# A change to a kernel

A Trainium2 kernel in raw Bass. Each change is traced through the code before it is run; then its result is given, and at the end why.

## The inputs

From the reference program:

~~~python
kernel_name = 'mk_adj_resnorm_d2_adj_r2_a623fd'
_drawn_inputs = setup_inputs
def setup_inputs(seed: int=0):
    np.random.seed(seed)
    _w = jnp.asarray
    def _rec_inputs():
        import jax
        import jax.numpy as jnp
        _gk = jax.random.key(seed)
        x = -0.000929 + 1 * jax.random.normal(jax.random.fold_in(_gk, 1), (8192, 64), jnp.float32)
        _a = jax.random.bernoulli(jax.random.fold_in(_gk, 2), 0.000488281, (8192, 8192))
        _a = jnp.logical_or(_a, jnp.swapaxes(_a, -1, -2))
        _a = jnp.logical_or(_a, jnp.eye(8192, dtype=bool))
        _af = _a.astype(jnp.float32)
        adj = _af
        return (x, adj)
    x, adj = _rec_inputs()
    def _L0_gnn_setup():
        import jax, jax.numpy as jnp
        import numpy as np
        N, D_IN, D_OUT = (8192, 64, 64)
        AVG_DEG = 32.0
        L2_EPS = 1e-12
        key = jax.random.key(seed)
        kx, ka, kw, kb = jax.random.split(key, 4)
        X = jax.random.normal(kx, (N, D_IN), dtype=jnp.float32)
        adj = (jax.random.uniform(ka, (N, N)) < AVG_DEG / N).astype(jnp.float32)
        bound = 1.0 / np.sqrt(2 * D_IN)
        W = jax.random.uniform(kw, (2 * D_IN, D_OUT), dtype=jnp.float32, minval=-bound, maxval=bound)
        b = jax.random.uniform(kb, (D_OUT,), dtype=jnp.float32, minval=-bound, maxval=bound)
        return {'X': X, 'adj': adj, 'W': W, 'b': b}
    _L0_gnn_all = _L0_gnn_setup()
    _L0_gnn_in = {k: v for k, v in _L0_gnn_all.items() if k in ('W', 'b')}
    del _L0_gnn_all
    def _L1_gnn_setup():
        import jax, jax.numpy as jnp
        import numpy as np
        N = 8192
        F = 64
        O = 64
        key = jax.random.key(seed)
        k1, k2, k3 = jax.random.split(key, 3)
        features = jax.random.normal(k1, (N, F), dtype=jnp.float32)
        adj = jax.random.uniform(k2, (N, N), dtype=jnp.float32)
        W = jax.random.normal(k3, (O, 2 * F), dtype=jnp.float32)
        return {'features': features, 'adj': adj, 'W': W}
    _L1_gnn_all = _L1_gnn_setup()
    _L1_gnn_in = {k: v for k, v in _L1_gnn_all.items() if k in ('W',)}
    del _L1_gnn_all
    return {'x': x, 'adj': adj, 'L0_gnn_W': _L0_gnn_in['W'], 'L0_gnn_b': _L0_gnn_in['b'], 'L1_gnn_W': _L1_gnn_in['W']}
def setup_inputs(seed=0):
    import zlib
    import numpy as np
    out = dict(_drawn_inputs(seed))
    spreads = {}
    factors = {'L0_gnn_b': 2.874}
    for name, (base, spread) in spreads.items():
        noise = np.random.default_rng([zlib.crc32(name.encode()), seed]).standard_normal(out[name].shape)
        drawn = base * np.exp(spread * noise) if base else spread * noise
        out[name] = jnp.asarray(drawn.astype(out[name].dtype))
    for name, factor in factors.items():
        out[name] = (out[name] * factor).astype(out[name].dtype)
    return out
~~~

## The kernel

This version passes the check below. Parts that the changes do not touch are left out, as marked.

~~~python
from contextlib import ExitStack
import concourse.bass as bass
from concourse import mybir
F32 = mybir.dt.float32
F16 = mybir.dt.float16
BF16 = mybir.dt.bfloat16
FP8 = mybir.dt.float8e4
U8 = mybir.dt.uint8
U16 = mybir.dt.uint16
U32 = mybir.dt.uint32
I32 = mybir.dt.int32
ALU = mybir.AluOpType
ACT = mybir.ActivationFunctionType
AX_X = mybir.AxisListType.X
N = 8192
F = 64
P = 128
NB = N // P
CH = 2048
NC = N // CH
CB = CH // P
R = 6
BR = 4
NE = NB // BR
# ... lines 25 to 27 left out
W = 8
HP = 2 * F
XW = HP + 1
GW = HP + XW
PK = P // 8
PKW = PK // 4
TG = 8
NV = NB // TG
# ... lines 36 to 45 stand in the diff
    return max(0, START[q] - LAG)
def seg(slot):
    return max(q for q in range(NQ) if START[q] <= slot)
def row_seg(n):
    return seg(min(n + 1, NB - 1))
TAIL = low(NQ - 1)
WIDTH = [W] * (NQ - 1) + [NB - TAIL]
# ... lines 53 to 62 left out
class Links:
    def __init__(self, eng, sem):
        self.eng, self.sem, self.n = eng, sem, 0
    def __call__(self, ins):
        self.n += 1
        ins.then_inc(self.sem, 1)
        self.eng.wait_ge(self.sem, self.n)
class LoopLinks:
    def __init__(self, eng, sem, settle, base):
        self.eng, self.sem, self.settle, self.base, self.n = eng, sem, settle, base, 0
    def __call__(self, ins):
        self.n += 1
        ins.then_inc(self.sem, 1)
# ... lines 76 to 80 left out
    def at(self, base):
        self.base, self.n = base, 0
def gnn_kernel(nc, x, adj, w0, b0, w1, out):
    ctx = ExitStack()
    with ctx:
        def sb(name, shape, dt):
            return ctx.enter_context(nc.sbuf_tensor(name, shape, dt))
        def ps(name, shape, dt):
            return ctx.enter_context(nc.psum_tensor(name, shape, dt))
        def sem(name):
            return ctx.enter_context(nc.semaphore(name))
        a_in = sb("a_in", [P, R, CH], F32)
        e8 = sb("e8", [P, NC, CH], FP8)
        pk = sb("pk", [P, 2, NB * PK], U8)
# ... lines 95 to 108 stand in the diff
        h_sb = sb("h_sb", [P, BR, F], F32)
        h_t = sb("h_t", [F, BR, P], F32)
        s_sb = sb("s_sb", [P, BR, F], F32)
        small = sb("small", [P, 8, BR], F32)
        fvar = sb("fvar", [P, 2, NB], F32)
        bad = sb("bad", [P, 4], F32)
        bad_i = sb("bad_i", [1, 1], I32)
        ident = sb("ident", [P, P], F32)
        id8 = sb("id8", [P, P], FP8)
        pow_f = sb("pow_f", [P, PK], F32)
        pow_bf = sb("pow_bf", [P, PK], BF16)
        ones_f = sb("ones_f", [P, P], F32)
        minus_half = sb("minus_half", [P, TG], F32)
        w0_sb = sb("w0_sb", [P, F], F32)
        w1_raw = sb("w1_raw", [F, P], F32)
# ... lines 124 to 133 stand in the diff
        o_sb = e8[:, :, :].rearrange("p c i -> p (c i)").bitcast(F32).rearrange("p (s k f) -> p s k f", s=4, f=F)
        sqf = t_sb[:, :, :].rearrange("p b i -> p (b i)").bitcast(F32).rearrange("p (s k f) -> p s k f", s=4, f=F)
        p_ps = ps("p_ps", [P, 2, 512], F32)
        s_ps = ps("s_ps", [P, 2, 512], F32)
        u_ps = ps("u_ps", [P, 2, 512], F32)
        c_ps = ps("c_ps", [P, BR, P], F32)
        z_ps = ps("z_ps", [P, BR, P], F32)
        v_ps = [t[:, :, :].rearrange("p a b -> p (a b)").rearrange("p (k f) -> p k f", f=HP)
# ... lines 142 to 147 stand in the diff
        s_const = sem("s_const")
        s_pow = sem("s_pow")
# ... lines 150 to 157 stand in the diff
        s_pk = sem("s_pk")
        s_store = sem("s_store")
        s_t = sem("s_t")
        s_sum = sem("s_sum")
        s_agg = sem("s_agg")
# ... lines 163 to 173 stand in the diff
        s_htps = sem("s_htps")
        s_ht = sem("s_ht")
        s_gps = sem("s_gps")
        s_ghi = sem("s_ghi")
        s_glo = sem("s_glo")
        s_acc = sem("s_acc")
# ... lines 180 to 195 left out
        x_v = x.rearrange("(n p) f -> p n f", p=P)
# ... lines 197 to 199 left out
        def stored(s, row, rows):
            w = WIDTH[s] * PKW
            return store[:, BASE[s] + row * w:BASE[s] + (row + rows) * w]
        def lows(n):
# ... lines 204 to 213 stand in the diff
            "p (s b i) -> p s b i", s=2, i=P)
        GQ = NB // BR
        tf_ps = [p_ps[:, i, :].rearrange("p (b i) -> p b i", i=P) for i in range(2)]
        g_x = sem("g_x")
        g_in = [sem(f"g_in{c}") for c in range(NC)]
# ... lines 219 to 247 left out
        def _(sp):
# ... lines 249 to 260 left out
            def general_sp():
                sp.sem_inc(g_out, 16)
                for q in range(NC):
                    sp.dma_start(g_feat[:, q * CB:(q + 1) * CB, 0:F], x_v[:, q * CB:(q + 1) * CB, :]).then_inc(g_x, 16)
# ... lines 265 to 274 left out
                sp.wait_ge(g_out, 16 * NE + 16)
            if_bad(sp, general_sp)
        @block.tensor
        def _(pe):
            def pack_chunk(n, c):
                pe.wait_ge(s_e, n * NC + c + 1)
                if c % 2 == 0 and n:
                    pe.wait_ge(s_pk, (n - 1) * 2 + c // 2 + 1)
                for b in range(CB):
                    at = ((c % 2) * CB + b) * PK
                    last = nc.tensor.matmul(p_ps[:, c // 2, at:at + PK], e8[:, c, b * P:(b + 1) * P],
                                            pow_bf[:, :], start=True, stop=True)
                last.then_inc(s_pps, 1)
            def sum_quarter(n, i):
                if i % 2 == 0:
                    pe.wait_ge(s_t, n * 2 + i // 2 + 1)
# ... lines 291 to 303 stand in the diff
            def catch_up(n, part):
                q, (r0, r1) = seg(n), piece(n)
# ... lines 306 to 308 left out
                        pe.wait_ge(s_uadd, turn(n))
                half = (r1 - r0 + 1) // 2
# ... lines 311 to 326 stand in the diff
                                            start=True, stop=not bias)
                    if bias:
# ... lines 329 to 341 stand in the diff
            def dense_h(e):
# ... lines 343 to 348 stand in the diff
            def tail_sums(j):
                pe.wait_ge(s_v, j + 1)
                if j >= 3:
                    pe.wait_ge(s_vadd, j - 2)
                at = TAIL + (j // NV) * W
# ... lines 354 to 360 stand in the diff
                    pe.sem_inc(t, 1)
                for layer in range(2):
                    w, bias = ((w0_sb, True), (w1_sb, False))[layer]
                    def transpose_group(n, g):
                        if g % (GQ // NC) == 0:
                            pe.wait_ge(g_in[g * NC // GQ], n * 16 + (layer * NB + 1) * 16)
                        if g >= 2:
                            pe.wait_ge(g_tsb, n * GQ + (layer * NB * GQ + g))
                        for b in range(BR):
                            col = (g * BR + b) * P
                            last = nc.tensor.transpose(tf_ps[g % 2][:, b, :],
                                                       a_in[:, col // CH, col % CH:col % CH + P], ident[:, :])
                        last.then_inc(g_tps, 1)
                    pe.wait_ge(g_ready, layer * NE + 1)
                    with pe.Fori(0, NB) as n:
# ... lines 376 to 378 left out
                        for g in range(GQ):
# ... lines 380 to 382 left out
                            for b in range(BR):
                                last = nc.tensor.matmul(s_ps[:, 0, 0:F + 1], g_t[:, g % 2, b, :],
                                                        g_feat[:, g * BR + b, :],
                                                        start=(g == 0 and b == 0), stop=(g == GQ - 1 and b == BR - 1))
                            last.then_inc(g_use, 1)
                    with pe.Fori(0, NE) as e:
                        b = e + layer * NE
                        pe.wait_ge(g_cat, b + 1)
                        for k in range(BR):
                            last = nc.tensor.transpose(c_ps[:, k, :], cat[:, k, :], ident[:, :])
                        last.then_inc(g_catps, 1)
                        pe.wait_ge(g_catt, b + 1)
# ... lines 395 to 401 stand in the diff
            last.then_inc(s_w1t, 1)
# ... lines 403 to 438 stand in the diff
            pe.wait_ge(s_glo, NE)
            for j in range(NV, 2 * NV):
                tail_sums(j)
                if j == NV + 4:
                    pe.wait_ge(s_bad, 1)
                    nc.tensor.matmul(c_ps[0:1, 0, 0:1], bad[:, 0:1], ones_f[:, 0:1], start=True,
                                     stop=True).then_inc(s_badps, 1)
            if_bad(pe, general_pe)
        @block.scalar
        def _(act):
# ... lines 449 to 454 stand in the diff
                t = n * NC + c
                act.wait_ge(s_in[t % R], 16 * (t // R + 1))
                if t >= 2:
                    act.wait_ge(s_half, t - 1)
                nc.scalar.activation(junk[:, t % 2, :], halves[t % R], ACT.Copy, scale=1.0 / 128,
                                     accum_out=half_sum[:, n, c:c + 1]).then_inc(s_half, 1)
            def take_packed(n, h):
                act.wait_ge(s_pps, n * NC + 2 * h + 2)
                if n >= 2:
                    act.wait_ge(s_t, (n - 2) * 2 + h + 1)
                    act.wait_ge(s_store, n - 1)
                nc.scalar.copy(pk[:, n % 2, h * 512:(h + 1) * 512], p_ps[:, h, :]).then_inc(s_pk, 1)
            def take_sums(n):
                e, k = n // BR, n % BR
                act.wait_ge(s_sum, n * 2 + 2)
                if k == 0 and e >= 2:
# ... lines 471 to 488 stand in the diff
                    act.wait_ge(s_gps, e)
                nc.scalar.copy(h_t[:, :, :].rearrange("p k i -> p (k i)"),
                               c_ps[0:F, :, :].rearrange("p k i -> p (k i)")).then_inc(s_ht, 1)
# ... lines 492 to 501 stand in the diff
                    act.wait_ge(s_fvar, g - 3)
                nc.scalar.activation(sqf[:, g % 4, :, :], acc[:, g * TG:(g + 1) * TG, :], ACT.Square
                                     ).then_inc(s_sq, 1)
            def finish(g):
# ... lines 506 to 508 left out
                for k in range(TG):
                    n = g * TG + k
                    last = nc.scalar.activation(o_sb[:, g % 4, k, :], acc[:, n, :], ACT.Copy,
                                                scale=fvar[:, 1, n:n + 1])
                last.then_inc(s_o, 1)
            def general_act():
                act.sem_inc(g_tsb, 1)
                for layer in range(2):
                    with act.Fori(0, NB) as n:
                        for g in range(GQ):
# ... lines 519 to 523 left out
                            nc.scalar.copy(g_t[:, g % 2, :, :], tf_ps[g % 2]).then_inc(g_tsb, 1)
                    with act.Fori(0, NE) as e:
                        b = e + layer * NE
                        act.wait_ge(g_catps, b + 2)
                        nc.scalar.copy(cat_t[:, :, :], c_ps[:, :, :]).then_inc(g_catt, 1)
                        act.wait_ge(g_zps, b + 1)
                        nc.scalar.activation(r_sb[:, :, :].rearrange("p k i -> p (k i)"), z_flat[:, 0:BR * F],
                                             ACT.Copy if layer else ACT.Relu).then_inc(g_z, 1)
            act.wait_ge(s_w1t, 1)
            nc.scalar.copy(w1_sb[:, :], c_ps[:, 0, 0:F])
            nc.scalar.copy(w2_sb[:, 0:F], c_ps[0:F, 2, 0:F])
            nc.scalar.copy(w2_sb[:, F:2 * F], c_ps[0:F, 1, 0:F]).then_inc(s_w1, 1)
# ... lines 536 to 571 stand in the diff
                if g < NV:
                    squares(g)
# ... lines 574 to 577 left out
        def _(dve):
            link = Links(dve, s_dve)
            bc = lambda t, k: t.unsqueeze(2).to_broadcast([P, k, F])
            dve.wait_ge(s_const, 1)
            link(nc.vector.tensor_copy(pow_f[:, :], ident[:, P - PK:P]))
            for g in range(6, -1, -1):
                link(nc.vector.scalar_tensor_tensor(out=pow_f[:, :], in0=pow_f[:, :], scalar=2.0,
# ... lines 585 to 601 stand in the diff
                link(nc.vector.tensor_reduce(small[0:rows, 0, 0:1], w, AX_X, ALU.add))
                link(nc.vector.tensor_scalar(small[0:rows, 0, 0:1], small[0:rows, 0, 0:1], 1.0 / F, None, ALU.mult))
                link(nc.vector.tensor_tensor(w, w, small[0:rows, 0, 0:1].to_broadcast([rows, F]), ALU.subtract))
            def weights():
# ... lines 606 to 613 left out
                nc.vector.tensor_scalar(w2_sb[:, F:2 * F], w2_sb[:, F:2 * F], 2 * GS / CS, None,
                                        ALU.mult).then_inc(s_w2, 1)
            def compare(n, c):
                t = n * NC + c
                dve.wait_ge(s_in[t % R], 16 * (t // R + 1))
                if t >= NC:
                    dve.wait_ge(s_pps, t - NC + 1)
                nc.vector.tensor_scalar(e8[:, c, :], a_in[:, t % R, :], 1.0, None, ALU.is_equal,
                                        saturate=False).then_inc(s_e, 1)
            def unpack_planes(plane, src):
                for g in range(8):
                    op, by = (ALU.logical_shift_left, 6 - g) if g < 7 else (ALU.logical_shift_right, 1)
                    ins = nc.vector.tensor_scalar(plane(g), src, by, BIT4, op, ALU.bitwise_and)
# ... lines 627 to 643 left out
            def add_piece(n):
                r0, r1 = piece(n)
                dve.wait_ge(s_ups, turn(n) + 1)
                dve.wait_ge(s_acc, (r1 - 1) // BR + 1)
                if turn(n):
                    dve.wait_ge(s_uadd, turn(n))
# ... lines 650 to 656 stand in the diff
                link(nc.vector.tensor_copy(dcol[:, rows], agg[:, par, :, 2 * HP:GW].rearrange("p k o -> p (k o)")))
# ... lines 658 to 667 stand in the diff
                                                         accum_out=small[:, 1, k:k + 1])
                link(ins)
                nc.vector.tensor_scalar(small[:, 1, :], small[:, 1, :], 1e-24, None, ALU.max).then_inc(s_var, 1)
            def residual(e):
# ... lines 672 to 678 stand in the diff
                for k in range(BR):
                    ins = nc.vector.scalar_tensor_tensor(out=q_sb[:, k, :], in0=y_sb[:, k, :],
                                                         scalar=small[:, 4, k:k + 1], in1=y_sb[:, k, :],
                                                         op0=ALU.subtract, op1=ALU.mult,
                                                         accum_out=small[:, 5, k:k + 1])
                link(ins)
                nc.vector.tensor_scalar(small[:, 5, :], small[:, 5, :], 1.0 / F, EPS, ALU.mult,
                                        ALU.add).then_inc(s_var, 1)
            def normalise(e):
                dve.wait_ge(s_root, e * 2 + 2)
                if e:
                    dve.wait_ge(s_htps, e)
                for k in range(BR):
                    ins = nc.vector.tensor_scalar(h_sb[:, k, :], y_sb[:, k, :], small[:, 4, k:k + 1],
                                                  small[:, 6, k:k + 1], ALU.subtract, ALU.mult)
                ins.then_inc(s_hn, 1)
            def low_part(e):
                rows = slice(e * BR, (e + 1) * BR)
                dve.wait_ge(s_ghi, e + 1)
                nc.vector.tensor_tensor(g_lo[:, rows, :], z_ps[:, :, 0:F], g_hi[:, rows, :],
                                        ALU.subtract).then_inc(s_glo, 1)
            def begin_acc(e):
                par = e % 2
                known = [k for k in range(BR) if lows(e * BR + k)]
                if known:
                    ks = slice(known[0], BR)
                    link(nc.vector.tensor_tensor(s_sb[:, ks, :], agg[:, par, ks, 0:F], agg[:, par, ks, F:HP], ALU.add))
                for k in range(BR):
                    n = e * BR + k
                    if k in known:
                        ins = nc.vector.scalar_tensor_tensor(out=acc[:, n, :], in0=z_ps[:, k, F:2 * F],
                                                             scalar=dcol[:, n:n + 1], in1=s_sb[:, k, :],
                                                             op0=ALU.mult, op1=ALU.add)
                    else:
                        ins = nc.vector.tensor_scalar(acc[:, n, :], z_ps[:, k, F:2 * F], dcol[:, n:n + 1], None,
                                                      ALU.mult)
                ins.then_inc(s_acc, 1)
            def unpack_tail(j):
                g, i = j % NV, j // NV
                if j >= VR:
                    dve.wait_ge(s_vps, j - VR + 1)
                dst = v_sb[:, j % VR, :, :].rearrange("p b i -> p (b i)").bitcast(U32).rearrange(
                    "p (r b w) -> p r b w", r=TG, w=P // 4)
                src = stored(NQ - 1, g * TG, TG).rearrange("p (r b w) -> p r b w", r=TG, w=PKW)
                unpack_planes(lambda t: dst[:, :, :, t * PKW:(t + 1) * PKW],
                              src[:, :, i * W:(i + 1) * W, :]).then_inc(s_v, 1)
            def add_tail(j):
                dve.wait_ge(s_vps, j + 1)
                if j >= NV:
                    dve.wait_ge(s_vadd, j)
                rows = acc[:, (j % NV) * TG:(j % NV + 1) * TG, :]
                link(nc.vector.tensor_tensor(rows, v_ps[j % 3][:, :, 0:F], rows, ALU.add))
                nc.vector.tensor_tensor(rows, v_ps[j % 3][:, :, F:HP], rows, ALU.add).then_inc(s_vadd, 1)
            def variance(g):
                rows = slice(g * TG, (g + 1) * TG)
                dve.wait_ge(s_sq, g + 1)
                link(nc.vector.tensor_reduce(fvar[:, 1, rows], sqf[:, g % 4, :, :], AX_X, ALU.add))
                nc.vector.scalar_tensor_tensor(out=fvar[:, 1, rows], in0=fvar[:, 1, rows], scalar=1.0 / F,
                                               in1=fvar[:, 0, rows], op0=ALU.mult, op1=ALU.add).then_inc(s_fvar, 1)
            def verdict():
                dve.wait_ge(s_half, NB * NC)
                tmp = u_sb[:, :, :].rearrange("p b i -> p (b i)").bitcast(F32)
                r_hs, sums, want = tmp[:, 0:NB * NC], tmp[:, NB * NC:NB * NC + NB], tmp[:, NB * NC + NB:NB * NC + 2 * NB]
                link(nc.vector.tensor_scalar(r_hs, hs_flat, ROUND, None, ALU.add))
                link(nc.vector.tensor_scalar(r_hs, r_hs, ROUND, None, ALU.subtract))
                link(nc.vector.tensor_tensor(r_hs, r_hs, hs_flat, ALU.not_equal))
                link(nc.vector.tensor_reduce(bad[:, 0:1], r_hs, AX_X, ALU.max))
                link(nc.vector.tensor_reduce(sums, half_sum[:, :, :], AX_X, ALU.add))
                link(nc.vector.tensor_scalar(want, dcol[:, :], 1.0 / CS, -1.0, ALU.mult, ALU.add))
# ... lines 748 to 755 stand in the diff
                link(nc.vector.tensor_reduce(sums[:, 0:1], bad[:, :], AX_X, ALU.max))
                nc.vector.tensor_copy(bad[:, 0:1], sums[:, 0:1]).then_inc(s_bad, 1)
# ... lines 758 to 796 stand in the diff
            unpack(NB - 1, 1)
            dve.wait_ge(s_half, NB * NC)
            dve.wait_ge(s_e, NB * NC)
# ... lines 800 to 822 stand in the diff
            unpack_tail(9)
            dve.wait_ge(s_acc, NE)
            add_tail(7)
            link(nc.vector.tensor_scalar(fvar[:, 0, :], dcol[:, :], 2 * GS / CS, None, ALU.mult))
# ... lines 827 to 839 left out
            nc.vector.tensor_copy(bad_i[0:1, 0:1], c_ps[0:1, 0, 0:1]).then_inc(s_flag, 1)
            def general_dve():
# ... lines 842 to 857 left out
                def variances(y):
                    gl(nc.vector.tensor_tensor(q_sb[:, :, :], y, y, ALU.mult))
                    gl(nc.vector.tensor_reduce(sm[:, 6, :], q_sb[:, :, :], AX_X, ALU.add))
                    nc.vector.tensor_scalar(sm[:, 6, :], sm[:, 6, :], 1.0 / F, EPS, ALU.mult,
                                            ALU.add).then_inc(g_var, 1)
                dve.sem_inc(g_took, 1)
                dve.wait_ge(g_x, 16 * NC)
                nc.vector.memset(g_feat[:, :, F:F + 1], 1.0).then_inc(g_ready, 1)
                for layer in range(2):
                    with dve.Fori(0, NB) as n:
# ... lines 868 to 870 left out
                        nc.vector.tensor_copy(g_agg[:, bass.ds(n, 1), :].rearrange("p a f -> p (a f)"),
                                              s_ps[:, 0, 0:F + 1]).then_inc(g_took, 1)
                    dve.wait_ge(g_took, (layer + 1) * NB + 1)
                    with dve.Fori(0, NE) as e:
# ... lines 875 to 886 left out
                        else:
                            nc.vector.tensor_tensor(cat[:, :, F:2 * F], total,
                                                    bc(rdeg2[:, bass.ds(e * BR, BR)], BR),
                                                    ALU.mult).then_inc(g_cat, 1)
                        dve.wait_ge(g_z, b + 1)
                        if layer == 0:
# ... lines 893 to 903 left out
                            nc.vector.tensor_tensor(feat, y_sb[:, :, :], bc(sm[:, 7, :], BR),
                                                    ALU.mult).then_inc(g_ready, 1)
                        else:
# ... lines 907 to 909 left out
                            dve.wait_ge(g_root, e + (2 * NE + 1))
                            nc.vector.tensor_tensor(o_sb[:, 0, 0:BR, :], y_sb[:, :, :], bc(sm[:, 7, :], BR),
                                                    ALU.mult).then_inc(g_o, 1)
# ... lines 913 to 916 left out
        def _(pool):
            link = Links(pool, s_pool)
            link(nc.gpsimd.memset(ident[:, :], 0.0))
            nc.gpsimd.memset(ones_f[:, :], 1.0)
            link(nc.gpsimd.memset(minus_half[:, :], -0.5))
# ... lines 922 to 928 stand in the diff
                nc.gpsimd.tensor_tensor(small[:, dst, :], small[:, src, :], minus_half[:, 0:BR],
                                        ALU.pow).then_inc(s_root, 1)
            def keep(n):
                pool.wait_ge(s_pk, n * 2 + 2)
                for s in range(row_seg(n), NQ):
                    at = low(s) * PKW
                    ins = nc.gpsimd.tensor_copy(stored(s, n, 1), pk_w[:, n % 2, at:at + WIDTH[s] * PKW])
                ins.then_inc(s_store, 1)
            def final_root(g):
                pool.wait_ge(s_fvar, g + 1)
                rows = slice(g * TG, (g + 1) * TG)
                nc.gpsimd.tensor_tensor(fvar[:, 1, rows], fvar[:, 1, rows], minus_half[:, :],
                                        ALU.pow).then_inc(s_froot, 1)
            def general_pool():
# ... lines 943 to 947 left out
                with pool.Fori(0, NE) as e:
                    g_root_step(0, e * 2 + 1)
                    g_root_step(1, e * 2 + 2)
                with pool.Fori(0, NE) as e:
                    g_root_step(1, e + (2 * NE + 1))
# ... lines 953 to 963 stand in the diff
            for g in range(NV):
                final_root(g)
# ... lines 966 to 981 left out
~~~

## The check

Each version is built for the chip and then run in the instruction-level simulator with its race detector on. The run must end, and the outputs must be finite and agree with the reference within bounds. A version can fail by a data race, a semaphore race, a deadlock, NaN or inf, wrong values, a read of memory that it has not written, or a refusal by the build. The simulator fills memory that was never written with NaN and refuses most reads of bytes that still belong to an earlier tile.

## Change 1, to the kernel above

~~~diff
--- before.py
+++ after.py
@@ -36,10 +36,10 @@
 VR = 6
 BIT4 = 0x40404040
 EPS = 1e-5
-XS = 2.0 ** 11
+YS = 2.0 ** 11
 GS = 2.0 ** 7
-CS = 2 * XS
-XSQ_MAX, XSQ_MIN = 1000.0, 2.0 ** -14
+CS = 2 * YS
+YSQ_MAX, YSQ_MIN = 1000.0 * YS * YS, 2.0 ** -14 * YS * YS
 W_MAX = 7.9
 ROUND = 8388608.0
 def low(q):
@@ -95,14 +95,15 @@
         t_sb = sb("t_sb", [P, NB, P], FP8)
         store = sb("store", [P, BASE[NQ]], U32)
         u_sb = sb("u_sb", [P, PIECE * W, P], FP8)
-        xh = sb("xh", [P, NB, GW + 1], F16)
-        xl = sb("xl", [P, NB, 2 * F], F32)
+        yg = sb("yg", [P, NB, GW + 1], F16)
+        x_sb = sb("x_sb", [P, NB, F], F32)
+        acc = sb("acc", [P, NB, F], F32)
         agg = sb("agg", [P, 2, BR, GW], F32)
         half_sum = sb("half_sum", [P, NB, NC], F32)
         junk = sb("junk", [P, 2, CH], U8)
         dcol = sb("dcol", [P, NB], F32)
-        xsq = sb("xsq", [P, NB], F32)
-        cat_t = sb("cat_t", [P, BR, P], F32)
+        ysq = sb("ysq", [P, NB], F32)
+        z_sb = sb("z_sb", [P, BR, F], F32)
         r_sb = sb("r_sb", [P, BR, F], F32)
         y_sb = sb("y_sb", [P, BR, F], F32)
         q_sb = sb("q_sb", [P, BR, F], F32)
@@ -124,10 +125,9 @@
         w1_sb = sb("w1_sb", [P, F], F32)
         w2_sb = sb("w2_sb", [F, 2 * F], F32)
         b0_sb = sb("b0_sb", [1, F], F32)
-        x_in = xl[:, :, 0:F]
-        acc = xl[:, :, F:2 * F]
-        g_hi, g_lo = (xh[:, :, i * F:(i + 1) * F] for i in range(2))
-        x_hi, x_lo = (xh[:, :, HP + i * F:HP + (i + 1) * F] for i in range(2))
+        wy_sb = sb("wy_sb", [F + 1, 2 * F], F32)
+        g_hi, g_lo = (yg[:, :, i * F:(i + 1) * F] for i in range(2))
+        y_hi, y_lo = (yg[:, :, HP + i * F:HP + (i + 1) * F] for i in range(2))
         scratch = store[:, BASE[NQ] - CB * F:BASE[NQ]].bitcast(F32).rearrange("p (b f) -> p b f", f=F)
         v_sb = a_in[:, :, :].rearrange("p c i -> p (c i)").bitcast(FP8).rearrange(
             "p (s b i) -> p s b i", s=VR, i=P)
@@ -142,6 +142,9 @@
                 for t in (u_ps, p_ps, s_ps)]
         u_rows = v_ps[0]
         z_flat = z_ps[:, :, :].rearrange("p k i -> p (k i)")
+        u_banks = u_ps[:, :, :].rearrange("p a (k i) -> p a k i", i=P)
+        xt_ps = [c_ps[:, :, :], u_banks[:, 0, :, :]]
+        y_ps = [z_ps[:, :, :], u_banks[:, 1, :, :]]
         s_in = [sem(f"s_in{i}") for i in range(R)]
         s_x = [sem(f"s_x{q}") for q in range(NC)]
         s_w = sem("s_w")
@@ -150,8 +153,12 @@
         s_w1t = sem("s_w1t")
         s_w1 = sem("s_w1")
         s_w2 = sem("s_w2")
-        s_xhi = sem("s_xhi")
-        s_xlo = sem("s_xlo")
+        s_wy = sem("s_wy")
+        s_xtps = sem("s_xtps")
+        s_xt = sem("s_xt")
+        s_yps = sem("s_yps")
+        s_yhi = sem("s_yhi")
+        s_ylo = sem("s_ylo")
         s_e = sem("s_e")
         s_half = sem("s_half")
         s_pps = sem("s_pps")
@@ -163,11 +170,6 @@
         s_u = sem("s_u")
         s_ups = sem("s_ups")
         s_uadd = sem("s_uadd")
-        s_mean = sem("s_mean")
-        s_catps = sem("s_catps")
-        s_catt = sem("s_catt")
-        s_zps = sem("s_zps")
-        s_r = sem("s_r")
         s_var = sem("s_var")
         s_root = sem("s_root")
         s_hn = sem("s_hn")
@@ -204,10 +206,11 @@
             return low(row_seg(n))
         agg_flat = agg[:, :, :, :].rearrange("p a k f -> p (a k f)")
         hs_flat = half_sum[:, :, :].rearrange("p n c -> p (n c)")
-        cat = agg_flat[:, 0:BR * 2 * F].rearrange("p (k f) -> p k f", f=2 * F)
+        x_t = agg_flat[0:F + 1, 0:2 * BR * P].rearrange("p (s k i) -> p s k i", s=2, i=P)
+        cat, cat_t = (agg_flat[:, i * BR * P:(i + 1) * BR * P].rearrange("p (k f) -> p k f", f=P) for i in range(2))
         nsum = s_sb
         degp1, rdeg2 = (hs_flat[:, i * NB:(i + 1) * NB] for i in range(2))
-        g_small = agg_flat[:, BR * 2 * F:BR * 2 * F + 8 * BR].rearrange("p (s k) -> p s k", k=BR)
+        g_small = agg_flat[:, 2 * BR * P:2 * BR * P + 8 * BR].rearrange("p (s k) -> p s k", k=BR)
         g_feat = store[:, 0:NB * (F + 1)].bitcast(F32).rearrange("p (n f) -> p n f", f=F + 1)
         g_agg = store[:, NB * (F + 1):2 * NB * (F + 1)].bitcast(F32).rearrange("p (n f) -> p n f", f=F + 1)
         g_t = store[:, 2 * NB * (F + 1):2 * NB * (F + 1) + 2 * BR * P].bitcast(F32).rearrange(
@@ -291,13 +294,13 @@
                 if i == 0 and n >= 2:
                     pe.wait_ge(s_agg, n - 1)
                 if n == 0:
-                    pe.wait_ge(s_xlo, i + 1)
+                    pe.wait_ge(s_ylo, (i + 1) * NE // NC)
                 for b in range(i * CB, (i + 1) * CB):
                     at = 0 if b < lows(n) else HP
-                    last = nc.tensor.matmul(s_ps[:, n % 2, at:GW], t_sb[:, b, :], xh[:, b, at:GW],
+                    last = nc.tensor.matmul(s_ps[:, n % 2, at:GW], t_sb[:, b, :], yg[:, b, at:GW],
                                             start=(b == 0), stop=False)
                 if i == 3:
-                    last = nc.tensor.matmul(s_ps[:, n % 2, HP:GW], id8[:, :], xh[:, n, HP:GW],
+                    last = nc.tensor.matmul(s_ps[:, n % 2, HP:GW], id8[:, :], yg[:, n, HP:GW],
                                             start=False, stop=True)
                 if i % 2:
                     last.then_inc(s_sum, 1)
@@ -311,16 +314,24 @@
                 for r in (range(half), range(half, r1 - r0))[part]:
                     for b in range(W):
                         last = nc.tensor.matmul(u_rows[:, r, :], u_sb[:, r * W + b, :],
-                                                xh[:, low(q - 1) + b, 0:HP], start=(b == 0), stop=(b == W - 1))
+                                                yg[:, low(q - 1) + b, 0:HP], start=(b == 0), stop=(b == W - 1))
                     if r == r1 - r0 - 1:
                         last.then_inc(s_ups, 1)
-            def transpose_cat(e):
-                pe.wait_ge(s_mean, e + 1)
-                if e:
-                    pe.wait_ge(s_ht, e)
-                for k in range(BR):
-                    last = nc.tensor.transpose(c_ps[:, k, :], xl[:, e * BR + k, :], ident[:, :])
-                last.then_inc(s_catps, 1)
+            def transpose_x(g):
+                pe.wait_ge(s_x[g * NC // NE], 16)
+                if g >= 2:
+                    pe.wait_ge(s_xt, g - 1)
+                for k in range(BR):
+                    last = nc.tensor.transpose(xt_ps[g % 2][0:F, k, :], x_sb[:, g * BR + k, :], ident[:, :])
+                last.then_inc(s_xtps, 1)
+            def dense_x(g):
+                pe.wait_ge(s_xt, g + 1)
+                if g >= 2:
+                    pe.wait_ge(s_ylo, g - 1)
+                for k in range(BR):
+                    last = nc.tensor.matmul(y_ps[g % 2][:, k, :], x_t[:, g % 2, k, :], wy_sb[:, :],
+                                            start=True, stop=True)
+                last.then_inc(s_yps, 1)
             def dense_products(src, w, bias):
                 for k in range(BR):
                     last = nc.tensor.matmul(z_flat[:, k * F:(k + 1) * F], src[:, k, :], w[:, :],
@@ -329,13 +340,10 @@
                         last = nc.tensor.matmul(z_flat[:, k * F:(k + 1) * F], ones_f[0:1, :], b0_sb[0:1, :],
                                                 start=False, stop=True)
                 return last
-            def dense(e):
-                pe.wait_ge(s_catt, e + 1)
-                if e:
-                    pe.wait_ge(s_acc, e)
-                dense_products(cat_t, w0_sb, True).then_inc(s_zps, 1)
             def transpose_h(e):
                 pe.wait_ge(s_hn, e + 1)
+                if e:
+                    pe.wait_ge(s_ht, e)
                 for k in range(BR):
                     last = nc.tensor.transpose(c_ps[0:F, k, :], h_sb[:, k, :], ident[:, :])
                 last.then_inc(s_htps, 1)
@@ -343,6 +351,8 @@
                 pe.wait_ge(s_ht, e + 1)
                 if e == 0:
                     pe.wait_ge(s_w2, 1)
+                else:
+                    pe.wait_ge(s_acc, e)
                 for k in range(BR):
                     last = nc.tensor.matmul(z_ps[:, k, :], h_t[:, k, :], w2_sb[:, :], start=True, stop=True)
                 last.then_inc(s_gps, 1)
@@ -354,7 +364,7 @@
                 for r in range(TG):
                     for b in range(W):
                         last = nc.tensor.matmul(v_ps[j % 3][:, r, :], v_sb[:, j % VR, r * W + b, :],
-                                                xh[:, at + b, 0:HP], start=(b == 0), stop=(b == W - 1))
+                                                yg[:, at + b, 0:HP], start=(b == 0), stop=(b == W - 1))
                 last.then_inc(s_vps, 1)
             def general_pe():
                 for t in (g_tps, g_use, g_catps):
@@ -395,7 +405,8 @@
                         dense_products(cat_t, w, bias).then_inc(g_zps, 1)
             pe.wait_ge(s_const, 1)
             pe.wait_ge(s_pow, 1)
-            pe.wait_ge(s_w, 48)
+            pe.wait_ge(s_w, 96)
+            pe.wait_ge(s_wy, 1)
             nc.tensor.transpose(c_ps[:, 0, 0:F], w1_raw[:, :], ident[0:F, 0:F])
             for i in range(2):
                 last = nc.tensor.transpose(c_ps[0:F, 1 + i, 0:F], w1_raw[:, i * F:(i + 1) * F], ident[0:F, 0:F])
@@ -403,36 +414,37 @@
             pe.wait_ge(s_w1, 1)
             for n in range(NB):
                 e, k = n // BR - 1, n % BR
-                if e >= 0 and k == 2:
-                    dense(e)
+                if e >= 0 and k == 3:
+                    dense_h(e)
                 for c in range(NC):
                     pack_chunk(n, c)
-                    if e >= 0 and (k, c) == (1, 3):
-                        transpose_cat(e)
+                    if n == 1:
+                        for g in range(c * NE // NC, (c + 1) * NE // NC):
+                            if g == 0:
+                                transpose_x(0)
+                            if g + 1 < NE:
+                                transpose_x(g + 1)
+                            dense_x(g)
+                    if e >= 0 and (k, c) == (2, 3):
+                        transpose_h(e)
                     if n == START[seg(n)] and n and c == 0:
                         pe.wait_ge(s_glo, low(seg(n)) // BR)
                     if n:
                         sum_quarter(n - 1, c)
-                    if e >= 0 and (k, c) == (3, 0):
-                        transpose_h(e)
                     if n >= START[1] and c in (1, 2):
                         catch_up(n, c - 1)
-                    if e >= 0 and (k, c) == (3, 1):
-                        dense_h(e)
             e = NE - 1
             for c in range(NC):
                 sum_quarter(NB - 1, c)
             pe.wait_ge(s_agg, NB)
             pe.wait_ge(s_uadd, NB - START[1])
             tail_sums(0)
-            transpose_cat(e)
             tail_sums(1)
-            dense(e)
             tail_sums(2)
+            transpose_h(e)
             tail_sums(3)
-            transpose_h(e)
+            dense_h(e)
             tail_sums(4)
-            dense_h(e)
             tail_sums(5)
             tail_sums(6)
             tail_sums(7)
@@ -449,6 +461,9 @@
             act.dma_start(w0_sb[:, :], w0[:, :]).then_inc(s_w, 16)
             act.dma_start(w1_raw[:, :], w1[:, :]).then_inc(s_w, 16)
             act.dma_start(b0_sb[0:1, :], b0.unsqueeze(0)).then_inc(s_w, 16)
+            for i in range(2):
+                act.dma_start(wy_sb[0:F, i * F:(i + 1) * F], w0[i * F:(i + 1) * F, :]).then_inc(s_w, 16)
+            act.dma_start(wy_sb[F:F + 1, 0:F], b0.unsqueeze(0)).then_inc(s_w, 16)
             halves = [a_in[:, i, :].bitcast(U16).rearrange("p (b two) -> p b two", two=2)[:, :, 1]
                       for i in range(R)]
             def sum_codes(n, c):
@@ -471,18 +486,6 @@
                     act.wait_ge(s_acc, e - 1)
                 at = 0 if lows(n) else HP
                 nc.scalar.copy(agg[:, e % 2, k, at:GW], s_ps[:, n % 2, at:GW]).then_inc(s_agg, 1)
-            def take_cat(e):
-                act.wait_ge(s_catps, e + 1)
-                if e:
-                    act.wait_ge(s_zps, e)
-                nc.scalar.copy(cat_t[:, :, :].rearrange("p k i -> p (k i)"),
-                               c_ps[:, :, :].rearrange("p k i -> p (k i)")).then_inc(s_catt, 1)
-            def take_z(e):
-                act.wait_ge(s_zps, e + 1)
-                if e:
-                    act.wait_ge(s_hn, e)
-                nc.scalar.activation(r_sb[:, :, :].rearrange("p k f -> p (k f)"), z_flat[:, 0:BR * F],
-                                     ACT.Relu).then_inc(s_r, 1)
             def take_h(e):
                 act.wait_ge(s_htps, e + 1)
                 if e:
@@ -492,10 +495,23 @@
             def take_g(e):
                 act.wait_ge(s_gps, e + 1)
                 nc.scalar.copy(g_hi[:, e * BR:(e + 1) * BR, :], z_ps[:, :, 0:F]).then_inc(s_ghi, 1)
-            def split_x(q):
-                act.wait_ge(s_x[q], 16)
-                nc.scalar.activation(x_hi[:, q * CB:(q + 1) * CB, :], x_in[:, q * CB:(q + 1) * CB, :],
-                                     ACT.Copy, scale=XS).then_inc(s_xhi, 1)
+            def take_xt(g):
+                act.wait_ge(s_xtps, g + 1)
+                if g >= 2:
+                    act.wait_ge(s_yps, g - 1)
+                else:
+                    act.wait_ge(s_wy, 1)
+                nc.scalar.copy(x_t[0:F, g % 2, :, :], xt_ps[g % 2][0:F, :, :]).then_inc(s_xt, 1)
+            def take_y(g):
+                act.wait_ge(s_yps, g + 1)
+                nc.scalar.copy(y_hi[:, g * BR:(g + 1) * BR, :], y_ps[g % 2][:, :, F:2 * F]).then_inc(s_yhi, 1)
+            def take_xs(c):
+                for g in range(c * NE // NC, (c + 1) * NE // NC):
+                    if g == 0:
+                        take_xt(0)
+                    if g + 1 < NE:
+                        take_xt(g + 1)
+                    take_y(g)
             def squares(g):
                 act.wait_ge(s_vadd, NV + g + 1)
                 if g >= 4:
@@ -536,36 +552,30 @@
             for n in range(NB):
                 e, k = n // BR - 1, n % BR
                 sum_codes(n, 0)
-                if e >= 0 and k == 2:
-                    take_z(e)
-                if n == 0:
-                    split_x(0)
+                if n == 1:
+                    take_xs(0)
+                if e >= 0 and k == 3:
+                    take_g(e)
                 sum_codes(n, 1)
-                if n == 0:
-                    split_x(1)
+                if n == 1:
+                    take_xs(1)
                 if n:
                     take_packed(n - 1, 1)
                 if n >= 2:
                     take_sums(n - 2)
-                if e >= 0 and k == 3:
+                sum_codes(n, 2)
+                if n == 1:
+                    take_xs(2)
+                take_packed(n, 0)
+                sum_codes(n, 3)
+                if n == 1:
+                    take_xs(3)
+                if e >= 0 and k == 2:
                     take_h(e)
-                sum_codes(n, 2)
-                if n == 0:
-                    split_x(2)
-                take_packed(n, 0)
-                if e >= 0 and k == 3:
-                    take_g(e)
-                sum_codes(n, 3)
-                if n == 0:
-                    split_x(3)
-                if e >= 0 and k == 1:
-                    take_cat(e)
             e = NE - 1
             take_packed(NB - 1, 1)
             take_sums(NB - 2)
             take_sums(NB - 1)
-            take_cat(e)
-            take_z(e)
             take_h(e)
             take_g(e)
             for g in range(NV + 1):
@@ -585,17 +595,23 @@
                                                     in1=ident[:, g * PK:(g + 1) * PK], op0=ALU.mult, op1=ALU.add))
             nc.vector.tensor_scalar(id8[:, :], ident[:, :], 2.0, None, ALU.mult, saturate=False)
             nc.vector.tensor_copy(pow_bf[:, :], pow_f[:, :]).then_inc(s_pow, 1)
-            link(nc.vector.memset(xh[:, :, 2 * HP:GW], XS))
-            def split_x(q):
-                dve.wait_ge(s_xhi, q + 1)
+            link(nc.vector.memset(yg[:, :, 2 * HP:GW], YS))
+            link(nc.vector.memset(wy_sb[F:F + 1, F:2 * F], 0.0))
+            link(nc.vector.memset(x_t[F:F + 1, :, :, :], 1.0))
+            dve.wait_ge(s_w, 96)
+            nc.vector.tensor_scalar(wy_sb[0:F, F:2 * F], wy_sb[0:F, F:2 * F], YS, None, ALU.mult).then_inc(s_wy, 1)
+            def split_y(c):
+                for g in range(c * NE // NC, (c + 1) * NE // NC):
+                    rows = slice(g * BR, (g + 1) * BR)
+                    dve.wait_ge(s_yps, g + 1)
+                    nc.vector.tensor_copy(acc[:, rows, :], y_ps[g % 2][:, :, 0:F])
+                    dve.wait_ge(s_yhi, g + 1)
+                    nc.vector.tensor_tensor(y_lo[:, rows, :], y_ps[g % 2][:, :, F:2 * F], y_hi[:, rows, :],
+                                            ALU.subtract).then_inc(s_ylo, 1)
+            def guard_y(q):
                 cols = slice(q * CB, (q + 1) * CB)
-                nc.vector.scalar_tensor_tensor(out=x_lo[:, cols, :], in0=x_in[:, cols, :], scalar=XS,
-                                               in1=x_hi[:, cols, :], op0=ALU.mult,
-                                               op1=ALU.subtract).then_inc(s_xlo, 1)
-            def guard_x(q):
-                cols = slice(q * CB, (q + 1) * CB)
-                link(nc.vector.tensor_tensor(scratch, x_in[:, cols, :], x_in[:, cols, :], ALU.mult))
-                link(nc.vector.tensor_reduce(xsq[:, cols], scratch, AX_X, ALU.add))
+                link(nc.vector.tensor_tensor(scratch, y_hi[:, cols, :], y_hi[:, cols, :], ALU.mult))
+                link(nc.vector.tensor_reduce(ysq[:, cols], scratch, AX_X, ALU.add))
             def centre_w(w, rows, one):
                 if one:
                     link(nc.vector.tensor_tensor(w[0:F, :], w[0:F, :], ident[0:F, 0:F], ALU.add))
@@ -650,7 +666,7 @@
                 rows = acc[:, r0:r1, :]
                 link(nc.vector.tensor_tensor(rows, u_rows[:, 0:r1 - r0, 0:F], rows, ALU.add))
                 nc.vector.tensor_tensor(rows, u_rows[:, 0:r1 - r0, F:HP], rows, ALU.add).then_inc(s_uadd, 1)
-            def mean(e):
+            def layer1(e):
                 rows = slice(e * BR, (e + 1) * BR)
                 dve.wait_ge(s_agg, (e + 1) * BR)
                 par = e % 2
@@ -658,10 +674,12 @@
                 link(nc.vector.reciprocal(small[:, 0, :], dcol[:, rows]))
                 link(nc.vector.tensor_tensor(s_sb[:, :, :], agg[:, par, :, HP:HP + F], agg[:, par, :, HP + F:2 * HP],
                                              ALU.add))
-                nc.vector.tensor_tensor(acc[:, rows, :], s_sb[:, :, :], bc(small[:, 0, :], BR),
-                                        ALU.mult).then_inc(s_mean, 1)
-            def norm(e):
-                dve.wait_ge(s_r, e + 1)
+                for k in range(BR):
+                    ins = nc.vector.scalar_tensor_tensor(out=z_sb[:, k, :], in0=s_sb[:, k, :],
+                                                         scalar=small[:, 0, k:k + 1], in1=acc[:, e * BR + k, :],
+                                                         op0=ALU.mult, op1=ALU.add)
+                link(ins)
+                link(nc.vector.tensor_scalar(r_sb[:, :, :], z_sb[:, :, :], 0.0, None, ALU.max))
                 for k in range(BR):
                     ins = nc.vector.scalar_tensor_tensor(out=q_sb[:, k, :], in0=r_sb[:, k, :], scalar=1.0,
                                                          in1=r_sb[:, k, :], op0=ALU.mult, op1=ALU.mult,
@@ -672,7 +690,7 @@
                 dve.wait_ge(s_root, e * 2 + 1)
                 for k in range(BR):
                     ins = nc.vector.scalar_tensor_tensor(out=y_sb[:, k, :], in0=r_sb[:, k, :],
-                                                         scalar=small[:, 2, k:k + 1], in1=x_in[:, e * BR + k, :],
+                                                         scalar=small[:, 2, k:k + 1], in1=x_sb[:, e * BR + k, :],
                                                          op0=ALU.mult, op1=ALU.add, accum_out=small[:, 3, k:k + 1])
                 link(ins)
                 link(nc.vector.tensor_scalar(small[:, 4, :], small[:, 3, :], 1.0 / F, None, ALU.mult))
@@ -748,8 +766,8 @@
                 link(nc.vector.scalar_tensor_tensor(out=sums, in0=want, scalar=127.0, in1=sums, op0=ALU.mult,
                                                     op1=ALU.not_equal))
                 link(nc.vector.tensor_reduce(bad[:, 2:3], sums, AX_X, ALU.max))
-                link(nc.vector.tensor_scalar(sums, xsq[:, :], XSQ_MAX, None, ALU.is_gt))
-                link(nc.vector.tensor_scalar(want, xsq[:, :], XSQ_MIN, None, ALU.is_lt))
+                link(nc.vector.tensor_scalar(sums, ysq[:, :], YSQ_MAX, None, ALU.is_gt))
+                link(nc.vector.tensor_scalar(want, ysq[:, :], YSQ_MIN, None, ALU.is_lt))
                 link(nc.vector.tensor_tensor(sums, sums, want, ALU.max))
                 link(nc.vector.tensor_reduce(bad[:, 3:4], sums, AX_X, ALU.max))
                 link(nc.vector.tensor_scalar(bad[:, 1:2], bad[:, 1:2], W_MAX * W_MAX, None, ALU.is_gt))
@@ -758,39 +776,38 @@
             for n in range(NB):
                 e, k = n // BR - 1, n % BR
                 compare(n, 0)
+                if n == 1:
+                    split_y(0)
                 if n:
                     unpack(n - 1, 0)
-                if e >= 0 and k == 3:
-                    normalise(e)
                 if n > START[1]:
                     add_piece(n - 1)
+                if e >= 0 and k == 2:
+                    residual(e)
                 compare(n, 1)
-                if n == 0:
-                    split_x(0)
+                if n == 1:
+                    split_y(1)
                 if n >= START[1]:
                     unpack_piece(n)
-                if e >= 0 and k == 2:
-                    norm(e)
+                if e >= 0 and k == 3:
+                    low_part(e)
+                    begin_acc(e)
                 compare(n, 2)
-                if n == 0:
-                    split_x(1)
-                    split_x(2)
+                if n == 1:
+                    split_y(2)
                 if n:
                     unpack(n - 1, 1)
                 if e >= 0 and k == 1:
-                    mean(e)
+                    layer1(e)
+                if e >= 0 and k == 2:
+                    normalise(e)
                 compare(n, 3)
-                if n == 0:
-                    split_x(3)
                 if n == 1:
+                    split_y(3)
+                if n == 2:
                     weights()
-                if 2 <= n < 6:
-                    guard_x(n - 2)
-                if e >= 0 and k == 2:
-                    residual(e)
-                if e >= 0 and k == 3:
-                    low_part(e)
-                    begin_acc(e)
+                if 3 <= n < 7:
+                    guard_y(n - 3)
             e = NE - 1
             unpack(NB - 1, 0)
             add_piece(NB - 1)
@@ -800,23 +817,22 @@
             dve.wait_ge(s_store, NB)
             unpack_tail(0)
             unpack_tail(1)
-            mean(e)
+            layer1(e)
             unpack_tail(2)
+            residual(e)
+            add_tail(0)
+            normalise(e)
             unpack_tail(3)
-            add_tail(0)
+            add_tail(1)
             unpack_tail(4)
-            norm(e)
-            add_tail(1)
+            add_tail(2)
             unpack_tail(5)
-            residual(e)
-            add_tail(2)
-            normalise(e)
-            unpack_tail(6)
-            add_tail(3)
-            unpack_tail(7)
-            add_tail(4)
             low_part(e)
             begin_acc(e)
+            add_tail(3)
+            unpack_tail(6)
+            add_tail(4)
+            unpack_tail(7)
             add_tail(5)
             unpack_tail(8)
             add_tail(6)
@@ -922,7 +938,7 @@
             nc.gpsimd.affine_select(out=ident[:, :], in_=ident[:, :], compare_op=ALU.not_equal, fill=1.0,
                                     base=0, pattern=[[-1, P]], channel_multiplier=1).then_inc(s_const, 1)
             for q in range(NC):
-                pool.dma_start(x_in[:, q * CB:(q + 1) * CB, :], x_v[:, q * CB:(q + 1) * CB, :]).then_inc(s_x[q], 16)
+                pool.dma_start(x_sb[:, q * CB:(q + 1) * CB, :], x_v[:, q * CB:(q + 1) * CB, :]).then_inc(s_x[q], 16)
             def root(i, e):
                 pool.wait_ge(s_var, e * 2 + i + 1)
                 src, dst = ((1, 2), (5, 6))[i]
@@ -953,11 +969,11 @@
             for n in range(NB):
                 e, k = n // BR - 1, n % BR
                 if e >= 0 and k == 2:
-                    root(0, e)
+                    root(1, e)
                 if n:
                     keep(n - 1)
-                if e >= 0 and k == 2:
-                    root(1, e)
+                if e >= 0 and k == 1:
+                    root(0, e)
             keep(NB - 1)
             root(0, NE - 1)
             root(1, NE - 1)
~~~

### Trace

1. Hunks in order.
- Constants: XS becomes YS, the guard bounds are scaled by YS².
- Buffers: xh becomes yg; xl splits into x_sb and acc; cat_t goes; z_sb and wy_sb arrive.
- PSUM views: xt_ps on c_ps and u_ps bank 0, y_ps on z_ps and u_ps bank 1.
- Semaphores: s_wy, s_xtps, s_xt, s_yps, s_yhi, s_ylo added; s_xhi, s_xlo, s_mean, s_catps, s_catt, s_zps, s_r removed.
- Views: x_t, cat and cat_t are laid in agg.
- PE: transpose_x and dense_x at n=1; transpose_cat and dense removed; h steps moved.
- ACT: three more DMAs on s_w; take_xt and take_y; take_cat and take_z removed.
- DVE: wy preparation, split_y, guard_y, layer1; loop and tail reordered.
- Pool: x goes to x_sb; root order changed.

2. Space and layout. xl held 64·128·4 = 32768 bytes per partition; x_sb plus acc hold 16384 each. cat_t gives back 2048, z_sb takes 1024 and wy_sb 512, so the total shrinks by 512. agg has 2·4·257 = 2056 floats. x_t uses 0..1023, cat 0..511, cat_t 512..1023, g_small 1024..1055. All fit.

3. Are wy_sb and x_t complete before use? DMAs fill rows 0..63 in both halves and row 64 columns 0..63; a memset fills row 64 columns 64..127. Six DMAs give 96, matching `dve.wait_ge(s_w, 96)`. `link(nc.vector.memset(x_t[F:F+1, :, :, :], 1.0))` precedes the s_wy increment, and take_xt(0) and (1) wait for s_wy. The 65-row stationary [65,128] and moving [65,128] give [128,128]. Start partition 64 is a quadrant start. Nothing unwritten is read.

4. Can n=1 lock? PE at c=0 issues T0, T1, D0, T2, D1, T3, D2, T4, D3.
T2 needs s_xt 1, T4 needs s_xt 3, D2 needs s_xt 3 and s_ylo 1, D3 needs s_xt 4 and s_ylo 2.
ACT runs X0, X1, Y0, X2 (s_xtps 3, s_yps 1), Y1, X3 (s_yps 2), Y2, X4 (s_xtps 5, s_yps 3), Y3. DVE gives s_ylo after each Y.
Every wait points backward. The last trip omits T16 under `if g + 1 < NE`; D15 needs s_xt 16 and s_ylo 14. sum_quarter(0,c) needs s_ylo 4, 8, 12, 16, which split_y(c) supplies before unpack(0,1). pack_chunk(1,2) needs s_pk 2, and take_packed(0,1) follows take_xs(1), already served. No cycle.

5. Does take_sums(0) overwrite x_t while PE still reads it? It waits s_sum 2, incremented by sum_quarter(0,3), which PE issues after D15. The Trainium skill's TensorE page says matmuls complete in program order. Ordered.

6. Who reads a y_ps bank, and when? After D_g increments s_yps to g+1, ACT does `act.wait_ge(s_yps, g + 1)` and copies `y_ps[g % 2][:, :, F:2 * F]`. DVE does `dve.wait_ge(s_yps, g + 1)` and at once `nc.vector.tensor_copy(acc[:, rows, :], y_ps[g % 2][:, :, 0:F])`. Its wait on s_yhi comes only after that copy.
For g=0 both read z_ps, one 2 KiB bank, all 128 partitions; for g=1 both read u_ps bank 1. Is there an order between the two reads? ACT's take_y waits for nothing from DVE at that g, and the copy waits for nothing from ACT's take_y(g). The same increment releases both.
The columns differ, but the skill's PSUM page counts a ScalarE read with a VectorE read on one bank and quadrant as a collision even at disjoint columns, with wrong data. So this is an unordered bank conflict, repeated for up to sixteen groups.

7. Does the older code order such pairs? low_part reads z_ps after `dve.wait_ge(s_ghi, e + 1)`, and begin_acc follows it. The y_lo subtract likewise waits for s_yhi. Only the acc copy is loose.

8. PE against those reads: D_g for g>=2 waits `s_ylo, g - 1`, which follows ACT's copy through s_yhi and the DVE copy by queue order. T_g waits s_xt g-1. dense_h(0) comes after s_ylo 16, transpose_h(0) after s_xt 16. Closed.

9. acc: the DVE copy is read by layer1 much later, after s_agg, which depends through PE on s_ylo. begin_acc overwrites the rows after layer1. In c_ps, transpose_h waits s_ht e; in z_ps, dense_h waits s_acc e. h_sb is held by s_htps, h_t by s_gps.

10. Steady loop, e=0: layer1 at n=5 needs s_agg 4, and take_sums(3) is in ACT's n=5. Pool root(0) follows keep(4). At n=6 residual gives s_var 2, root(1) answers, normalise gives s_hn 1, PE transposes at c=3, ACT takes h at the end of n=6. At n=7 dense_h, take_g and low_part follow. weights at n=2 provides s_w2 in time. No cycle.

11. Tail: tail_sums(3) needs s_v 4 and s_vadd 1. DVE gives unpack_tail(3) and add_tail(0) before low_part, which waits through dense_h(15). tail_sums(4) needs s_v 5 and s_vadd 2, also earlier. add_tail(7) still waits s_acc 16.

12. Values: wy holds W0's lower rows times 2048 and its upper rows with b0, so layer1 forms sum/degree plus self plus bias. y is about 0.41 in spread, scaled near 840, safe in fp16. The row sum of squares near 4.5e7 lies between 256 and 4.2e9, so the guard stays quiet. scratch lies in the last segment's rows 48..63, if TAIL is 48 as NV and W suggest; that is stored long after n=6.

13. Forecast: deadlock, values and coverage close. What stays open is step 6, two engines reading one PSUM bank after one increment with nothing between them. It is met first at n=1, g=0. Whether the check treats two reads as a conflict is the remaining doubt; on the chip rule it is one, so a bank conflict is the likeliest failure.

Verdict before the run: it fails with a data race (chance of passing: 45 in 100).

### Result

The version failed with a data race.

~~~text
PsumBankConflict: PSUM bank conflict (core 0): Activation READ(z_ps) and the earlier DVE READ(z_ps) both use PSUM bank 7, partitions 0-31, and nothing orders them: the earlier instruction is DVE instruction #20 and engine Activation is only synchronized with DVE instructions through #19.
Prior Instruction I-15244 : DVE TensorCopy wait:S[s_yps]>=1 out=[dt.float32@acc_set:[[4096, 128], [1, 256]]] in=[dt.float32@z_ps_set:[[512, 128], [128, 4], [1, 64]]] 
Current Instruction I-13328 : ACT TensorCopy wait:S[s_yps]>=1 out=[dt.float16@yg_set+128:[[16512, 128], [258, 4], [1, 64]]] in=[dt.float32@z_ps_set+64:[[512, 128], [128, 4], [1, 64]]]  update:S[s_yhi]++1
~~~

## Trying a fix

Step 6 found this: at `g = 0`, DVE instruction #20, the `acc` copy in `split_y`, and Activation's `y_hi` copy in `take_y` both read `z_ps`, bank 7, released by the same `s_yps` count of 1. The DVE copy needs `s_yhi` before its read, as the subtract already has.

~~~diff
--- before.py
+++ after.py
@@ -604,7 +604,6 @@
                 for g in range(c * NE // NC, (c + 1) * NE // NC):
                     rows = slice(g * BR, (g + 1) * BR)
-                    dve.wait_ge(s_yps, g + 1)
+                    dve.wait_ge(s_yhi, g + 1)
                     nc.vector.tensor_copy(acc[:, rows, :], y_ps[g % 2][:, :, 0:F])
-                    dve.wait_ge(s_yhi, g + 1)
                     nc.vector.tensor_tensor(y_lo[:, rows, :], y_ps[g % 2][:, :, F:2 * F], y_hi[:, rows, :],
                                             ALU.subtract).then_inc(s_ylo, 1)
~~~

`take_y` raises `s_yhi` only after its own wait on `s_yps` and its read, so one wait orders both DVE reads after PE and ACT. The next ACT read of that bank needs `dense_x(g + 2)`, which waits for `s_ylo` at `g + 1`. DVE already needed the same `s_yhi` count within that group, so no cycle is added. No space or count changes. A later fault hidden by this early stop is the remaining risk. Chance of passing: 87 in 100.

The patched version passed the check.

The run confirms that both `split_y` reads, placed after `s_yhi`, clear the conflict; the patched version was not run on a chip. This cures the fault and gives up only the overlap of the `acc` copy with ACT's read of that bank. The forecast's `dense_x(g + 2)` exists only up to `g = 13`. For `g = 14` the next ACT read of `z_ps` is `take_g(0)`, held by `pe.wait_ge(s_ylo, (i + 1) * NE // NC)` at 16.

## Why change 1 failed

The deciding rule is on the Trainium skill's PSUM page: a ScalarE read and a VectorE read of one bank and quadrant collide when they overlap. Before the change, x was split in SBUF, and the printed DVE reads of `z_ps` came after ACT's copy through `s_ghi`, so the split had no such pair. A chip would be harmed if the reads overlapped: the page reports `PSUM_COLLISION` with mostly wrong data. That harm was not run here.

The trace in hindsight. The forecast was right, and step 6 decided it. The result settles the doubt in step 13, "Whether the check treats two reads as a conflict": it does. Step 7's finding, "Only the acc copy is loose", agrees with the repair. One detail of step 4 is false: it has `split_y(c)` supply all four counts of `s_ylo` "before unpack(0,1)", but at n=1 DVE runs `split_y(3)` after `compare(n, 3)`, and so after `unpack(n - 1, 1)`. The conclusion of that step still stands, since `sum_quarter(0, 3)` waits for `s_ylo` 16 itself and nothing that `split_y(3)` waits for depends on that sum. Step 12 guessed the place of `scratch` ("if TAIL is 48 as NV and W suggest"), because the lines that set START and BASE are left out. The closing of deadlock and values in steps 4 and 10 to 12 is not tested by the failing run, which stopped earlier; the patched version, with only the waits in `split_y` changed, agrees with it in the simulator.

To carry over. When a change lets ScalarE and VectorE both access one PSUM bank in the same 32-partition quadrant, check that some chain of waits orders one access after the other, even where both only read and their columns are disjoint. A TensorE increment that releases both engines orders neither against the other.
